# A change to a kernel

A Trainium2 kernel in raw Bass. Each change is traced through the code before it is run; then its result is given, and at the end why.

## The inputs

From the reference program:

~~~python
kernel_name = 'mk_gnn_resnorm_d4_gnn_r16_f1b5cd'
~~~

The reference program's inputs, by name, type and shape:

~~~text
x: float32 [6250, 160]
src: int32 [100000]
dst: int32 [100000]
edge_attr_16: float32 [100000, 16]
edge_attr_3: float32 [100000, 3]
edge_attr_4: float32 [100000, 4]
edge_attr_64: float32 [100000, 64]
node_vec1: float32 [6250, 1]
L0_gnn_gamma_s: float32 [64]
L0_gnn_beta_s: float32 [64]
L0_gnn_gamma_v: float32 [32]
L0_gnn_Ws_src: float32 [64, 64]
L0_gnn_Wv_src: float32 [32, 32]
L0_gnn_Ws_dst: float32 [64, 64]
L0_gnn_Wv_dst: float32 [32, 32]
L0_gnn_W_rbf: float32 [16, 224]
L0_gnn_W_alpha: float32 [96, 64]
L0_gnn_alpha_dot: float32 [1, 4, 16]
L0_gnn_Ws_val: float32 [96, 64]
L0_gnn_Wv_val: float32 [128, 32]
L0_gnn_Wg: float32 [64, 32]
L0_gnn_w2_ss: float32 [64]
L0_gnn_w2_sv: float32 [64]
L0_gnn_w2_vs: float32 [32]
L0_gnn_w2_vv0: float32 [32]
L0_gnn_w2_vv1: float32 [32]
L0_gnn_Ws_vlin: float32 [96, 64]
L0_gnn_Wv_vlin: float32 [128, 32]
L0_gnn_Wps: float32 [64, 64]
L0_gnn_Wpv: float32 [32, 32]
L1_gnn_W_skip0: float32 [64, 96]
L1_gnn_W_skip1: float32 [32, 32]
L1_gnn_W_nl0: float32 [64, 64]
L1_gnn_W_nl1: float32 [32, 32]
L1_gnn_W_fc1: float32 [64, 64]
L1_gnn_W_fc2: float32 [64, 224]
L1_gnn_W_out_s: float32 [96, 96]
L1_gnn_W_out_v: float32 [128, 32]
L2_gnn_Wfc1: float32 [16, 64]
L2_gnn_Wfc2: float32 [64, 192]
L2_gnn_Wsc0: float32 [64, 64]
L2_gnn_Wsc1: float32 [32, 32]
L2_gnn_Wl1_0: float32 [64, 64]
L2_gnn_Wl1_1: float32 [32, 32]
L2_gnn_Wl2_s: float32 [96, 64]
L2_gnn_Wl2_v: float32 [96, 32]
L2_gnn_Wa: float32 [96, 1]
L3_gnn_lin1_ws: float32 [64, 64]
L3_gnn_lin1_wv: float32 [32, 32]
L3_gnn_fc_w1: float32 [64, 64]
L3_gnn_fc_w2: float32 [64, 224]
L3_gnn_sc_ws: float32 [64, 96]
L3_gnn_sc_wv: float32 [32, 32]
L3_gnn_lin2_ws: float32 [96, 96]
L3_gnn_lin2_wv: float32 [128, 32]
~~~

## The kernel

This version passes the check below. Parts that the changes do not touch are left out, as marked.

~~~python
import concourse.bass as bass
from concourse import mybir
from contextlib import ExitStack
P = 128
G = 2
F = 160
CS, CV = 64, 32
EA16, EA64, EA3 = 10, 26, 90
RD, RS = EA3, 64 + 9
RH, TPW = 10, 544
NEG = 1.0e30
EPS = 1e-5
R3, R2 = 3.0 ** 0.5, 2.0 ** 0.5
class Sig:
    def __init__(self, handle, per):
        self.h, self.per, self.base, self.total, self.unroll = handle, per, 0, 0, 2
    def done(self, i, u, m=None):
        return i * (self.unroll * self.per) + (
            self.base + 4 * self.per + u * self.per + (self.per if m is None else m))
    def free(self, i, u, slots=2):
        return i * (self.unroll * self.per) + (
            self.base + 4 * self.per + u * self.per + self.per - slots * self.per)
# ... lines 23 to 25 left out
    def at(self, k):
        return k + self.base
# ... lines 28 to 33 left out
def build(nc, ins, out, N, E, CH):
    fp32, i32 = mybir.dt.float32, mybir.dt.int32
    ALU, ACT, AX = mybir.AluOpType, mybir.ActivationFunctionType, mybir.AxisListType
    IOff = bass.IndirectOffsetOnAxis
    NB, NBX, T, NP = sizes(N, E, CH)
# ... lines 39 to 42 left out
    with ctx:
        def sb(name, shape, dt=fp32):
            return ctx.enter_context(nc.sbuf_tensor(name, shape, dt))
# ... lines 46 to 60 left out
        def sig4(name, per=1, steps=0):
            return sig(name, per, steps, 4)
        def mark(name, total):
            if name not in known:
                known[name] = Mark(sem(name))
            known[name].base += known[name].total
            known[name].total = total
            return known[name]
        def start(eng):
            while fresh:
                s = fresh.pop()
                eng.sem_inc(s.h, 4 * s.per)
        QP = NP // 4
# ... lines 74 to 78 left out
        X = sb("X", [P, NBX, F])
# ... lines 80 to 82 left out
        iota1 = sb("iota1", [P, P])
# ... lines 84 to 89 left out
        w_specs = {
# ... lines 91 to 93 left out
            "svT": (64, 96), "ad": (P, 64),
# ... lines 95 to 101 left out
        W = {k: sb("w_" + k, list(s)) for k, s in w_specs.items()}
        rec = sb("rec", [P, 4, G, RH])
        efr = sb("efr", [P, 4, G * 64])
        gat = sb("gat", [P, 4, G, F])
        oh = sb("oh", [P, 4, G, P])
# ... lines 107 to 122 left out
        gatx = shared[:, 0:1792].rearrange("p (u g f) -> p u g f", u=4, g=G)
        cross = shared[:, 1792:1984].rearrange("p (g k c) -> p g k c", g=G, k=3)
        vy = shared[:, 2560:2560 + G * 288].rearrange("p (g m k c) -> p g m k c", g=G, m=3, k=3)
        msg = sb("msg", [P, 2, G, F])
# ... lines 127 to 133 stand in the diff
        mnew = sb("mnew", [P, 2, 4])
        mdiff = sb("mdiff", [P, 2, 4])
        msc = sb("msc", [P, 4, 4])
        dlt = sb("dlt", [P, 2, G, 4])
        pex = sb("pex", [P, 2, G, 4])
        vsv = sb("vsv", [P, 2, G, F])
        hw = sb("hw", [P, 2, G, 164])
# ... lines 141 to 143 left out
        tb = vsv.rearrange("p u g f -> p (u g) f")
# ... lines 145 to 148 left out
        y_s = hw[:, :, 0, 0:160]
        sgm = th[:, :, 0, :]
        BK = [ps(f"bank{k}") for k in range(8)]
# ... lines 152 to 206 left out
        A = ins
# ... lines 208 to 270 left out
        with nc.Block() as block:
            @block.sync
            def _(sp):
                sp.wait_ge(setup_zero, 1)
                sp.dma_start(X[:, :, :], A["x"].rearrange("(b p) f -> p b f", p=P)).then_inc(x_in, 16)
# ... lines 276 to 283 left out
            @block.vector
            def _(ve):
# ... lines 286 to 291 left out
                def scale(name, r0, r1, by):
                    nc.vector.tensor_scalar_mul(W[name][r0:r1, :], W[name][r0:r1, :], by).then_inc(wprep, 1)
                ve.wait_ge(weights_in, 16 * len(loads))
                scale("os1", 0, 96, 1 / 32)
                scale("ov1", 0, 64, R3 / 32)
                scale("ov1", 64, 96, 1 / 32)
                scale("ov1", 96, 128, R3 / R2 / 32)
                scale("ts2", 0, 64, 1 / 8)
                scale("tv2", 0, 96, 32 ** -0.5)
                scale("xs2", 0, 64, 1 / 8)
                scale("xv2", 0, 96, 32 ** -0.5)
                scale("os2", 0, 64, 96 ** -0.5 / 8)
                scale("os2", 64, 96, 96 ** -0.5 / 8 / R3)
# ... lines 305 to 322 left out
                nc.vector.tensor_copy(W["svT"][:, :], BK[0][0:64, 0:96]).then_inc(wprep, 1)
                nc.vector.tensor_copy(W["ad"][:, :], BK[1][:, 0:64]).then_inc(wprep, 1)
                nc.vector.tensor_copy(node_a[:, :], BK[3][:, 0:NBX]).then_inc(wprep, 1)
                ve.wait_ge(wpe, 2)
                nc.vector.tensor_copy(W["alpha0"][:, 128:160], BK[2][0:96, 0:32]).then_inc(wprep, 1)
# ... lines 328 to 330 left out
            def _(po):
                nc.gpsimd.memset(ident[:, :], 0.0).then_inc(ramp_done, 1)
                nc.gpsimd.memset(tril[:, :], 1.0).then_inc(ramp_done, 1)
                po.wait_ge(ramp_done, 2)
# ... lines 335 to 345 left out
            def _(pe):
# ... lines 347 to 352 left out
                nc.tensor.matmul(BK[1][:, 0:64], ones[0:1, :], W["adr"][:, :], start=True, stop=True).then_inc(wpe, 1)
# ... lines 354 to 370 left out
        pool_tick = sem("pool_tick")
# ... lines 372 to 378 left out
        def bucket_vector(ve, s):
            with ve.Fori(0, HB) as i:
                for u in range(2):
                    b = bass.ds(i * 2 + u, 1)
                    ve.wait_ge(added[s].h, added[s].free(i, u))
# ... lines 384 to 394 left out
            nc.vector.tensor_copy(tot, BK[7][:, 0:NBX]).then_inc(off_step, 1)
# ... lines 396 to 408 left out
            nc.vector.tensor_tensor(offp, offp, BK[7][:, 64:64 + NBX], ALU.add).then_inc(off_step, 1)
            ve.wait_ge(off_step, c + 9)
            ve.wait_ge(added[s].h, added[s].done(HB - 1, 1))
            with ve.Fori(0, HB) as i:
                for u in range(2):
                    b = bass.ds(i * 2 + u, 1)
                    ve.wait_ge(added2[s].h, added2[s].free(i, u))
                    nc.vector.tensor_scalar(eqb[:, u, :], blkf[s], bidx[:, b], offp[:, b],
                                            ALU.is_equal, ALU.mult).then_inc(shifted[s].h, 1)
# ... lines 418 to 437 left out
        def bucket_tensor(pe, s):
# ... lines 439 to 449 left out
            nc.tensor.matmul(BK[7][:, 64:64 + NBX], tril[:, :], cnt, start=True, stop=True).then_inc(off_step, 1)
# ... lines 451 to 455 left out
        with nc.Block() as block:
# ... lines 457 to 478 left out
            def _(po):
                for s in range(2):
                    po.wait_ge(keys_split, 8)
# ... lines 482 to 508 left out
        def first_vector(ve):
            def stats(b):
                if b >= 2:
                    ve.wait_ge(first_gathered.h, first_gathered.at(b - 1))
                nc.vector.bn_stats(bn6[:, b % 2, :], X[:, b, 0:64]).then_inc(first_seen.h, 1)
# ... lines 514 to 543 left out
        def first_scalar(ac):
# ... lines 545 to 549 left out
            def copies(b):
# ... lines 551 to 556 left out
                nc.scalar.activation(xT[0:96, u, 128:256], first_pT[u][0:96, 128:256], ACT.Copy,
                                     scale=W["gam_v"][:, :]).then_inc(first_rowsT.h, 1)
            def rows_out(b):
# ... lines 560 to 562 left out
                nc.scalar.activation(tb[:, b % 4, :], first_pM[b % 2][:, 0:160], ACT.Copy).then_inc(first_tb_ready.h, 1)
# ... lines 564 to 608 left out
        with nc.Block() as block:
            @block.sync
            def _(sp):
                start(sp)
                def attr(i, u, first):
                    if not first:
                        sp.wait_ge(placed[u], i * (16 * CH))
                        sp.sem_inc(sp_tick, 1)
# ... lines 617 to 629 left out
            def _(ve):
# ... lines 631 to 637 left out
                nc.vector.reduce_sum(norms[:, 0, :], sq3, AX.X).then_inc(unit_step, 1)
# ... lines 639 to 656 left out
            def _(po):
                with po.Fori(0, NCH // 2) as i:
                    for u in range(2):
                        po.wait_ge(attr_in[u], i * 32 + 32)
                        po.sem_inc(pool_tick, 1)
# ... lines 662 to 666 left out
                for u in range(2):
                    po.wait_ge(placed[u], (NCH // 2) * 16 * CH)
# ... lines 669 to 679 left out
        def product_scalar(i, u, s, slot, L):
            t = tp[:, slot]
            for g in range(G):
                for k in range(3):
                    lo = 96 + L.vs * k
                    last = nc.scalar.activation(t[:, g, lo:lo + 64], s[:, g, :], ACT.Copy,
                                                scale=rec[:, u % 4, g, L.y + k:L.y + k + 1])
            return last
        def product_vector(ve, L, i, u, sv, w, y0, slot, pooled, part1, part2, sv_ready, axes_done):
# ... lines 689 to 695 left out
            if w is not None:
                ve.wait_ge(axes_done.h, axes_done.free(i, u, 1))
# ... lines 698 to 747 left out
        def load_records(sp, L, i, u, done):
            lo, w = L.head
            sp.dma_start(rec[:, u, :, 0:w], L.records[i, u, :, :, lo:lo + w]).then_inc(done, 16)
            sp.dma_start(efr[:, u, 0:G * L.efw].rearrange("p (g f) -> p g f", g=G),
                         L.records[i, u, :, :, L.ef:L.ef + L.efw]).then_inc(done, 16)
        def edge_loop(L):
            rec_in = [mark(f"rec_in{u}", 32 * QP) for u in range(4)]
# ... lines 755 to 767 left out
            summed = sig4("summed", 1, NP)
# ... lines 769 to 773 left out
            pE, pH, ramp = BK[0][:, 0:128], BK[0][:, 128:256], BK[1][:, 0:P]
            pW, pS = [BK[2], BK[3]], [BK[4], BK[5]]
# ... lines 776 to 783 left out
            with nc.Block() as block:
                @block.sync
                def _(sp):
                    start(sp)
                    def records(i, u, first=False):
                        if not first:
                            sp.wait_ge(tp_ready.h, tp_ready.free(i, u, 4))
                            sp.sem_inc(sp_tick, 1)
                            sp.wait_ge(axes_done.h, axes_done.free(i, u, 4))
                            sp.sem_inc(sp_tick, 1)
# ... lines 794 to 800 left out
                def _(po):
                    if L.n == 2:
                        nc.gpsimd.memset(tp[:, :, :, 64 + 384:64 + 385], 1.0).then_inc(zeroed.h, 1)
                    def gather(i, u):
                        po.wait_ge(rec_in[u].h, rec_in[u].at(i * 32 + 32))
                        po.sem_inc(pool_tick, 1)
                        po.wait_ge(tp_ready.h, tp_ready.free(i, u, 4))
                        po.sem_inc(pool_tick, 1)
# ... lines 809 to 817 left out
                def _(ac):
                    def features(i, u):
                        ac.wait_ge(ef_t.h, ef_t.done(i, u))
                        nc.scalar.activation(efT[0:EW, u % 2, :], pE[0:EW, :], ACT.Copy).then_inc(ef_ready.h, 1)
                    def activated(i, u):
                        ac.wait_ge(hid.h, hid.done(i, u))
                        func, by = {1: (ACT.Relu, 1.0), 2: (ACT.Silu, 0.25), 3: (ACT.Silu, 0.125)}[L.n]
                        nc.scalar.activation(hT[:, u % 2, :], pH, func, scale=by).then_inc(hid_ready.h, 1)
                    def scaled(i, u):
                        ac.wait_ge(w_ready.h, w_ready.done(i, u))
                        for g in range(G):
                            c = slice(224 * g + 64, 224 * g + 160)
                            done = nc.scalar.activation(pW[u % 2][:, c], pW[u % 2][:, c], ACT.Copy,
                                                        scale=rec[:, u % 4, g, L.y0:L.y0 + 1])
                        done.then_inc(w_scaled.h, 1)
                    def axes(i, u):
                        ac.wait_ge(sv_ready.h, sv_ready.done(i, u))
                        t = tp[:, u % 2]
                        for g in range(G):
                            for k in range(3):
                                lo = 64 + 96 + VS * k
                                done = nc.scalar.activation(t[:, g, lo:lo + 64], t[:, g, 0:64], ACT.Copy,
                                                            scale=rec[:, u, g, L.y + k:L.y + k + 1])
# ... lines 841 to 859 left out
                def _(pe):
                    def transposed(i, u, first=False):
                        pe.wait_ge(rec_in[u].h, rec_in[u].at(i * 32 + 32))
                        if not first:
                            pe.wait_ge(hid_ready.h, hid_ready.free(i, u, 1))
# ... lines 865 to 869 left out
                    def weights(i, u):
                        pe.wait_ge(hid_ready.h, hid_ready.done(i, u))
                        pe.wait_ge(tp_ready.h, tp_ready.free(i, u))
                        nc.tensor.matmul(pW[u % 2][:, 0:448], hT[:, u % 2, :], fc2[:, :], start=True, stop=True)\
                            .then_inc(w_ready.h, 1)
                    def sums(i, u, g):
                        if g == 0:
                            pe.wait_ge(tp_ready.h, tp_ready.done(i, u))
                            pe.wait_ge(axes_done.h, axes_done.done(i, u))
                            pe.wait_ge(kept.h, kept.free(i, u))
                        done = nc.tensor.matmul(pS[u % 2][:, 0:TW], oh[:, u, g, :], tp[:, u % 2, g, 64:64 + TW],
                                                start=g == 0, stop=g == G - 1)
                        if g == G - 1:
                            done.then_inc(summed.h, 1)
# ... lines 884 to 903 left out
                def _(ve):
                    nc.vector.tensor_copy(ramp, iota1[:, :]).then_inc(zeroed.h, 1)
# ... lines 906 to 909 left out
                    def product(i, u, ahead):
# ... lines 911 to 915 left out
                        ve.wait_ge(rec_in[u].h, rec_in[u].at(i * 32 + 32))
                        ve.wait_ge(gat_in[u].h, gat_in[u].at(i * 32 + 32))
                        ve.wait_ge(summed.h, summed.free(i, u))
# ... lines 919 to 949 left out
                    def block_of(i, u):
                        return ve.value_load(L.blocks[0:1, bass.ds(i * 4 + u, 1)], min_val=0, max_val=NB - 1)
                    def keep(i, u, b):
                        ve.wait_ge(summed.h, summed.done(i, u))
                        row = acc[:, bass.ds(b, 1), :].rearrange("p o f -> p (o f)")
                        ve.wait_ge(kept.h, kept.free(i, u, 1))
                        nc.vector.tensor_tensor(row, row, pS[u % 2][:, 0:TW], ALU.add).then_inc(kept.h, 1)
# ... lines 957 to 959 left out
                    for u in range(2, 4):
                        product(0, u, (0, u - 2, block_of(0, u - 2))).then_inc(tp_ready.h, 1)
                    with ve.Fori(1, QP) as i:
                        for u in range(4):
                            back = (i - 1, u + 2) if u < 2 else (i, u - 2)
                            product(i, u, (*back, block_of(*back))).then_inc(tp_ready.h, 1)
# ... lines 966 to 968 left out
        def node_pass(n):
# ... lines 970 to 975 left out
            gated = mark("gated_out", NB if n in (1, 3) else 0)
# ... lines 977 to 998 left out
            with nc.Block() as block:
                @block.vector
                def _(ve):
# ... lines 1002 to 1025 left out
                    def gate(b):
# ... lines 1027 to 1040 left out
                        ve.wait_ge(gated.h, gated.at(b + 1))
# ... lines 1042 to 1067 left out
                    def stats(b):
# ... lines 1069 to 1071 left out
                        nc.vector.bn_stats(bn6[:, b % 2, :], X[:, b, :]).then_inc(seen.h, 1)
# ... lines 1073 to 1098 left out
                @block.tensor
                def _(pe):
                    def turn(b):
# ... lines 1102 to 1111 left out
                        nc.tensor.transpose(pX_[u][0:96, 0:128], X[:, b, 0:96], ident[:, :])
                        nc.tensor.transpose(pX_[u][0:96, 128:256], X[:, b, 64:160], ident[:, :])
# ... lines 1114 to 1151 left out
                    def turn_normed(b):
# ... lines 1153 to 1155 left out
                        nc.tensor.transpose(pT[0:96, 0:128], X[:, b, 0:96], ident[:, :])
                        nc.tensor.transpose(pT[0:96, 128:256], X[:, b, 64:160], ident[:, :])\
# ... lines 1158 to 1172 left out
                @block.scalar
                def _(ac):
                    def gates(b):
                        ac.wait_ge(made.h, made.at(b + 1))
                        if n == 3:
                            ac.wait_ge(prepared.h, prepared.at(1))
                        if b >= 2:
                            ac.wait_ge(y_made.h, y_made.at(b - 1))
                        by = half_a[:, b:b + 1] if n == 3 else 0.5
                        nc.scalar.activation(sgm[:, b % 2, :], pO[b % 2][:, 0:96], ACT.Tanh, scale=by)\
                            .then_inc(gated.h, 1)
                    def copies(b):
# ... lines 1185 to 1188 left out
                        if n == 0:
                            nc.scalar.activation(xT[0:80, u, :], pX_[u][0:80, 0:256], ACT.Copy).then_inc(copied.h, 1)
                        else:
                            nc.scalar.activation(xT[0:96, u, :], pX_[u][0:96, 0:256], ACT.Copy)
                            nc.scalar.activation(aT[0:VS, u, :], pA[u][0:VS, :], ACT.Copy).then_inc(copied.h, 1)
                    def copies_normed(b):
# ... lines 1195 to 1198 left out
                        nc.scalar.activation(xnT[0:96, u, :], pT[0:96, 0:256], ACT.Copy).then_inc(rowsT.h, 1)
                    def rows_out(b):
# ... lines 1201 to 1204 left out
                        nc.scalar.activation(tb[:, b % 4, :], pM[:, 0:160], ACT.Copy, scale=by).then_inc(tb_ready.h, 1)
# ... lines 1206 to 1210 left out
                    for k in range(NB + D + 4):
                        if n in (1, 3) and 0 <= k - 1 < NB:
                            gates(k - 1)
# ... lines 1214 to 1221 left out
                @block.sync
                def _(sp):
                    start(sp)
                    if final:
                        for lo in range(0, NB, 7):
# ... lines 1227 to 1229 left out
                            if full > lo:
                                sp.dma_start(out[lo * P:full * P, :].rearrange("(b p) f -> p b f", p=P),
                                             X[:, lo:full, :]).then_inc(out_done, 16)
                            if hi == NB:
                                sp.dma_start(out[(NB - 1) * P:N, :], X[0:LAST, NB - 1, :]).then_inc(out_done, 16)
# ... lines 1235 to 1244 left out
        def layer0_edges(L):
            rec_in = [mark(f"rec_in{u}", 32 * QP) for u in range(4)]
            gat_in = [mark(f"gat_in{u}", 32 * QP) for u in range(4)]
            pooled1, pooled2 = sig4("pooled", 1, NP), sig4("pooled2", 1, NP)
            oh_ready = sig4("oh_ready", 1, NP)
# ... lines 1250 to 1259 left out
            part1b, part2b, tp2_ready = sig4("part1b", 1, NP), sig4("part2b", 1, NP), sig4("tp2_ready", 1, NP)
            t1, t1c = sig4("t1", 2, NP), sig4("t1c", 2, NP)
            t2, t2c = sig4("t2", 2, NP), sig4("t2c", 2, NP)
            val_ready = sig4("val_ready", 1, NP)
# ... lines 1264 to 1270 stand in the diff
            m_step, mnew_ready = sig4("m_step", 1, NP), sig4("mnew_ready", 1, NP)
            msc_ready = sig4("msc_ready", 1, NP)
            mg_ready = sig4("mg_ready", 1, NP)
            dlt_ready = sig4("dlt_ready", 1, NP)
            pex_ready = sig4("pex_ready", 1, NP)
            h_ready = sig4("h_ready", 1, NP)
            hw_ready = sig4("hw_ready", 1, NP)
# ... lines 1278 to 1284 stand in the diff
            extras_q = extras.rearrange("p (i c) r -> p i c r", c=4)
            srow_i = srow.bitcast(i32)
            acc = ACC[:, 0:NBX * 164].rearrange("p (b f) -> p b f", b=NBX)
# ... lines 1288 to 1294 stand in the diff
            def flat(a):
                return a.rearrange("p o f -> p (o f)")
            def pipeline(eng, step, early=None):
                for j in range(4):
# ... lines 1299 to 1310 left out
            def block_of(eng, i, u):
                return bass.ds(eng.value_load(L.blocks[0:1, bass.ds(i * 4 + u, 1)], min_val=0, max_val=NB - 1), 1)
            with nc.Block() as block:
                @block.sync
                def _(sp):
                    start(sp)
                    def records(i, u, first=False):
                        if not first:
                            sp.wait_ge(tp2_ready.h, tp2_ready.free(i, u, 4))
                            sp.sem_inc(sp_tick, 1)
                            sp.wait_ge(axes2.h, axes2.free(i, u, 4))
                            sp.sem_inc(sp_tick, 1)
                        load_records(sp, L, i, u, rec_in[u].h)
                    def src_rows(i, h, first=False):
                        if not first:
                            sp.wait_ge(src_placed[h], i * 64)
                            sp.sem_inc(sp_tick, 1)
                        sp.dma_start(srow[:, h, :, 0:65], attrs_q[:, i, h, :, EA64 - 1:EA3]).then_inc(src_rows_in[h], 16)
                        held = extras_q[:, bass.ds(i * 2 + h, 1)].rearrange("p o c r -> p (o c) r")
                        sp.dma_start(srow[:, h, :, 65:68], held[:, :, 0:3]).then_inc(src_rows_in[h], 16)
                        sp.dma_start(srow[:, h, :, 68:74], held).then_inc(src_rows_in[h], 16)
# ... lines 1332 to 1343 left out
                @block.gpsimd
                def _(po):
                    def scatter(i, u):
                        h = u // 2
                        if u % 2 == 0:
                            po.wait_ge(src_rows_in[h], i * 48 + 48)
                            po.sem_inc(pool_tick, 1)
# ... lines 1351 to 1355 left out
                    def gather(i, u):
                        s4 = u % 4
                        po.wait_ge(rec_in[s4].h, rec_in[s4].at(i * 32 + 32))
                        po.sem_inc(pool_tick, 1)
                        po.wait_ge(msg_ready.h, msg_ready.free(i, u, 4))
                        po.sem_inc(pool_tick, 1)
                        for g in range(G):
                            nc.gpsimd.indirect_dma_start(
                                out=gat[:, s4, g, :], out_offset=None, in_=tables[0][:, :],
                                in_offset=IOff(ap=rec[:, s4, g, 1:2].bitcast(i32), axis=0))\
                                .then_inc(gat_in[s4].h, 16)
                    def part(i, u, sv, ready, used, slot, pooled):
                        po.wait_ge(ready.h, ready.done(i, u))
                        po.sem_inc(pool_tick, 1)
# ... lines 1370 to 1377 stand in the diff
                            gather(*a)
                        if c:
                            part(*c, vsv[:, c[1] % 2], gated, tp2_ready, 1, pooled2)
# ... lines 1381 to 1383 left out
                    pipeline(po, step, scattering)
                    for h in range(2):
                        po.wait_ge(src_placed[h], SQ * 64)
                @block.scalar
                def _(ac):
                    def copy_product(i, u, turned_, copied_, read, into):
                        ac.wait_ge(read.h, read.free(i, u, 1))
                        for g in range(G):
                            ac.wait_ge(turned_.h, turned_.done(i, u, g + 1))
                            nc.scalar.activation(into[:, g, :], pT[g][:, :], ACT.Copy).then_inc(copied_.h, 1)
                    def step(at):
# ... lines 1395 to 1397 left out
                        if a:
                            ac.wait_ge(turned.h, turned.done(*a))
                            nc.scalar.activation(efT[0:32, a[1] % 2, :], pE[0:32, 0:128], ACT.Copy)
                            ac.wait_ge(mg_ready.h, mg_ready.free(*a, 4))
                            nc.scalar.activation(ohT[:, a[1] % 4].rearrange("p g e -> p (g e)"), pE[:, 128:384],
                                                 ACT.Copy).then_inc(copied.h, 1)
# ... lines 1404 to 1406 left out
                        if d:
                            ac.wait_ge(dlt_ready.h, dlt_ready.done(*d))
                            ac.wait_ge(hw_ready.h, hw_ready.free(*d))
                            nc.scalar.activation(pex[:, d[1] % 2], dlt[:, d[1] % 2], ACT.Exp)\
                                .then_inc(pex_ready.h, 1)
                            ac.wait_ge(mnew_ready.h, mnew_ready.done(*d))
                            ac.wait_ge(scaled.h, scaled.free(*d, 4))
                            nc.scalar.activation(msc[:, d[1] % 4], mdiff[:, d[1] % 2], ACT.Exp)\
                                .then_inc(msc_ready.h, 1)
                        if b:
# ... lines 1417 to 1423 stand in the diff
                            last.then_inc(xm0_ready.h, 1)
                            ac.wait_ge(squashed.h, squashed.done(*c))
                            ac.wait_ge(t2.h, t2.free(*c, 1))
                            product_scalar(*c, vsv[:, c[1] % 2, :, 0:64], 1, L).then_inc(axes2.h, 1)
                        if b:
                            ac.wait_ge(xm_ready.h, xm_ready.free(*b))
                            nc.scalar.activation(mb[:, b[1] % 2], oh[:, b[1] % 4], ACT.Copy, bias=-NEG, scale=NEG)\
                                .then_inc(minus_ready.h, 1)
                        if b:
                            s2 = b[1] % 2
# ... lines 1434 to 1441 stand in the diff
                            nc.scalar.activation(vsv[:, s2, :, 0:64], th[:, s2, :, 0:64], ACT.Copy,
                                                 bias=0.5, scale=0.5)
                            nc.scalar.activation(th2[:, :, 64:96], th[:, s2, :, 64:96], ACT.Copy,
                                                 bias=0.5, scale=0.5).then_inc(squashed.h, 1)
                    pipeline(ac, step)
                @block.tensor
                def _(pe):
# ... lines 1449 to 1459 left out
                    def logits_turned(i, u):
                        pe.wait_ge(xm_ready.h, xm_ready.done(i, u))
                        pe.wait_ge(top.h, top.free(i, u, 1))
# ... lines 1463 to 1465 left out
                    def step(at):
                        a, b, c, d, e = at
                        if e:
                            pe.wait_ge(hw_ready.h, hw_ready.done(*e))
                            pe.wait_ge(kept.h, kept.free(*e, 1))
                            for g in range(G):
                                last = nc.tensor.matmul(pS, oh[:, e[1] % 4, g, :], hw[:, e[1] % 2, g, :],
                                                        start=g == 0, stop=g == G - 1)
                            last.then_inc(summed.h, 1)
                        if d:
                            product_turned(*d, 1, tp2_ready, axes2, t2, t1c, c)
                            pe.wait_ge(mnew_ready.h, mnew_ready.done(*d))
                            for g in range(G):
                                last = nc.tensor.matmul(pG[:, 4 * g:4 * g + 4], ohT[:, d[1] % 4, g, :],
                                                        mnew[:, d[1] % 2, :], start=True, stop=True)
                            last.then_inc(mg_ready.h, 1)
                        if a:
                            s4 = a[1] % 4
                            pe.wait_ge(rec_in[s4].h, rec_in[s4].at(a[0] * 32 + 32))
                            pe.wait_ge(oh_ready.h, oh_ready.done(*a))
                            pe.wait_ge(copied.h, copied.free(*a, 1))
                            nc.tensor.transpose(pE[0:32, 0:128], efr[:, s4, 0:G * L.efw], ident[:, :])
                            for g in range(G):
                                last = nc.tensor.transpose(pE[:, 128 + 128 * g:256 + 128 * g], oh[:, s4, g, :],
                                                           ident[:, :])
                            last.then_inc(turned.h, 1)
                        if d:
                            pe.wait_ge(dlt_ready.h, dlt_ready.done(*d))
                            for g in range(G):
                                pe.wait_ge(t2c.h, t2c.done(*d, g + 1))
                                hd = pHv[:, g, :].rearrange("p (h f) -> p h f", h=4)
# ... lines 1497 to 1505 left out
                        if a:
                            row = block_of(pe, *a)
                            pe.wait_ge(copied.h, copied.done(*a))
                            pe.wait_ge(msg_ready.h, msg_ready.free(*a, 1))
                            for g in range(G):
                                last = nc.tensor.matmul(pB[:, F * g:F * g + F], ohT[:, s4, g, :],
                                                        flat(TD[:, row, :]), start=True, stop=True)
                            last.then_inc(dst_ready.h, 1)
                            pe.wait_ge(tp1_ready.h, tp1_ready.free(*a, 1))
                            nc.tensor.matmul(pW[:, 0:448], efT[0:32, a[1] % 2, :], W["rbf0"][:, :],
                                             start=True, stop=True).then_inc(w_ready.h, 1)
                        if b:
                            pe.wait_ge(gated.h, gated.free(*b, 1))
                            pe.wait_ge(leak.h, leak.free(*b, 1))
# ... lines 1520 to 1529 left out
                            logits_turned(*c)
                    pipeline(pe, step)
                @block.vector
# ... lines 1533 to 1539 stand in the diff
                        nc.vector.tensor_tensor(msg[:, u % 2], gat[:, u % 4], pB[:, 0:320].rearrange(
                            "p (g f) -> p g f", g=G), ALU.add).then_inc(msg_ready.h, 1)
                    def distances(i, u):
                        ve.wait_ge(mg_ready.h, mg_ready.done(i, u))
# ... lines 1544 to 1569 stand in the diff
                                xm[:, 1, h, :], mb[:, u % 2, 1, :], a4[:, u % 2, 1, h:h + 1], xm[:, 0, h, :],
                                ALU.add, ALU.max)
                        last.then_inc(xm_ready.h, 1)
                    def highest(i, u):
                        ve.wait_ge(xm_t.h, xm_t.done(i, u))
                        nc.vector.reduce_max(tm[:, :], pX[:, :].rearrange("p (h e) -> p h e", h=4),
                                             AX.X).then_inc(top.h, 1)
                    def maxima(i, u, block):
                        mrow = flat(M[:, block, :])
                        ve.wait_ge(top.h, top.done(i, u))
                        ve.sem_inc(ve_tick, 1)
                        nc.vector.tensor_tensor(mnew[:, u % 2, :], mrow, tm[:, :], ALU.max).then_inc(m_step.h, 1)
# ... lines 1582 to 1598 stand in the diff
                            ve.wait_ge(h_ready.h, h_ready.done(*d))
                            ve.sem_inc(ve_tick, 1)
                        rowh = row.rearrange("p (h f) -> p h f", h=4)
                        ve.wait_ge(msc_ready.h, msc_ready.done(i, u))
                        ve.wait_ge(kept.h, kept.free(i, u, 1))
                        nc.vector.tensor_tensor(rowh, rowh, msc[:, u % 4, :].unsqueeze(2).to_broadcast([P, 4, 41]),
                                                ALU.mult).then_inc(scaled.h, 1)
                        ve.wait_ge(scaled.h, scaled.done(i, u))
                        ve.wait_ge(summed.h, summed.done(i, u))
                        nc.vector.tensor_tensor(row, row, pS, ALU.add).then_inc(kept.h, 1)
                    def weigh(i, u):
                        s2 = u % 2
# ... lines 1611 to 1637 stand in the diff
                            i, u = b
                            ve.wait_ge(msg_ready.h, msg_ready.done(i, u))
                            ve.wait_ge(w_ready.h, w_ready.done(i, u))
                            ve.wait_ge(t1.h, t1.free(i, u, 1))
                            product_vector(ve, L, i, u, msg[:, u % 2], pW[:, 0:448].rearrange(
                                "p (g f) -> p g f", g=G), rec[:, u % 4, :, 2:3], 0, pooled1, part1a, part2a,
                                           sv1_ready, axes1)\
                                .then_inc(tp1_ready.h, 1)
                        if c:
                            logits(*c)
                            gates(*c)
                        if e:
# ... lines 1650 to 1655 stand in the diff
                            ve.wait_ge(gated.h, gated.done(i, u))
# ... lines 1657 to 1662 stand in the diff
        node_pass(0)
        for k in range(1, 4):
            edge_loop(layer(k))
            node_pass(k)
# ... lines 1667 to 1709 left out
~~~

## The check

Each version is built for the chip and then run in the instruction-level simulator with its race detector on. The run must end, and the outputs must be finite and agree with the reference within bounds. A version can fail by a data race, a semaphore race, a deadlock, NaN or inf, wrong values, a read of memory that it has not written, or a refusal by the build. The simulator fills memory that was never written with NaN and refuses most reads of bytes that still belong to an earlier tile.

## Change 1, to the kernel above

~~~diff
--- before.py
+++ after.py
@@ -127,7 +127,6 @@
         th = sb("th", [P, 2, G, 96])
         th2 = sb("th2", [P, G, 96])
         la2 = sb("la2", [P, G, 64])
-        lk = sb("lk", [P, G, 64])
         la = sb("la", [P, G, 64])
         a4 = sb("a4", [P, 2, G, 4])
         tm = sb("tm", [P, 4])
@@ -1264,7 +1263,10 @@
             squashed = sig4("squashed", 1, NP)
             gate_step = sig4("gate_step", 1, NP)
             gated = sig4("gated_e", 1, NP)
-            leak = sig4("leak", 3, NP)
+            leak = sig4("leak", 1, NP)
+            bent = sig4("bent", 1, NP)
+            dotted = sig4("dotted", 1, NP)
+            logit_ready = sig4("logit_ready", 1, NP)
             xm_ready = sig4("xm_ready", 1, NP)
             xm_t = sig4("xm_t", 1, NP)
             top = sig4("top", 1, NP)
@@ -1278,7 +1280,7 @@
             summed = sig4("summed", 1, NP)
             scaled = sig4("scaled", 1, NP)
             kept = sig4("kept", 1, NP)
-            zeroed_acc = mark("sums_zeroed", 1)
+            zeroed_acc = mark("sums_zeroed", 2)
             src_rows_in = [sem(f"src_rows_in{h}") for h in range(2)]
             src_placed = [sem(f"src_placed{h}") for h in range(2)]
             SQ = T // 8
@@ -1288,7 +1290,7 @@
             M = ACC[:, 8200:8200 + NBX * 4].rearrange("p (b h) -> p b h", b=NBX)
             TD = ACC[:, 8400:8400 + NBX * F].rearrange("p (b f) -> p b f", b=NBX)
             pE, pW, pB, pT, pV, pX = BK[0], BK[1], BK[2], [BK[3], BK[4]], BK[5], BK[6]
-            pH, pG, pS = BK[7][:, 0:320], BK[7][:, 320:328], BK[7][:, 328:492]
+            pH, pG, pS = BK[7][:, 0:328], BK[7][:, 328:336], BK[7][:, 336:500]
             pVv = pV[:, :].rearrange("p (g f) -> p g f", g=G)
             pHv = pH.rearrange("p (g f) -> p g f", g=G)
             mT1, mT2 = mT, mTb
@@ -1370,8 +1372,34 @@
                         po.wait_ge(used.h, used.free(i, u, 1))
                         po.sem_inc(pool_tick, 1)
                         product_pool(L, sv, u % 4, slot).then_inc(pooled.h, 1)
+                    def one_hot(i, u):
+                        s4 = u % 4
+                        po.wait_ge(rec_in[s4].h, rec_in[s4].at(i * 32 + 32))
+                        po.sem_inc(pool_tick, 1)
+                        po.wait_ge(summed.h, summed.free(i, u, 4))
+                        po.sem_inc(pool_tick, 1)
+                        for g in range(G):
+                            last = nc.gpsimd.tensor_scalar(oh[:, s4, g, :], iota1[:, :], rec[:, s4, g, 0:1], None,
+                                                           ALU.is_equal)
+                        last.then_inc(oh_ready.h, 1)
+                    def along_dot(i, u):
+                        po.wait_ge(leak.h, leak.done(i, u))
+                        po.sem_inc(pool_tick, 1)
+                        po.wait_ge(logit_ready.h, logit_ready.free(i, u, 1))
+                        po.sem_inc(pool_tick, 1)
+                        nc.gpsimd.scalar_tensor_tensor(la2[:, :, :], la[:, :, :], 0.2, la[:, :, :],
+                                                       ALU.mult, ALU.max).then_inc(bent.h, 1)
+                        po.wait_ge(bent.h, bent.done(i, u))
+                        po.sem_inc(pool_tick, 1)
+                        nc.gpsimd.tensor_tensor(la2[:, :, :], la2[:, :, :],
+                                                W["ad"][:, :].unsqueeze(1).to_broadcast([P, G, 64]), ALU.mult)\
+                            .then_inc(dotted.h, 1)
                     def step(at):
                         a, b, c, d, e = at
+                        if c:
+                            along_dot(*c)
+                        if a:
+                            one_hot(*a)
                         if b:
                             part(*b, msg[:, b[1] % 2], msg_ready, tp1_ready, 0, pooled1)
                         if a:
@@ -1417,7 +1445,7 @@
                             copy_product(*b, t1, t1c, val_ready, mT1)
                         if c:
                             ac.wait_ge(minus_ready.h, minus_ready.done(*c))
-                            ac.wait_ge(leak.h, leak.done(*c))
+                            ac.wait_ge(logit_ready.h, logit_ready.done(*c))
                             for h in range(4):
                                 last = nc.scalar.activation(xm[:, 0, h, :], mb[:, c[1] % 2, 0, :], ACT.Identity,
                                                             bias=a4[:, c[1] % 2, 0, h:h + 1])
@@ -1434,8 +1462,9 @@
                             ac.wait_ge(val_ready.h, val_ready.done(*b))
                             nc.scalar.activation(th[:, s2], pVv[:, :, 64:160], ACT.Tanh, scale=0.5)\
                                 .then_inc(gate_step.h, 1)
-                            ac.wait_ge(leak.h, leak.free(*b, 1))
-                            nc.scalar.activation(lk[:, :, :], pVv[:, :, 0:64], ACT.Copy, scale=0.2)
+                            ac.wait_ge(dotted.h, dotted.free(*b, 1))
+                            nc.scalar.activation(la[:, :, :], pVv[:, :, 0:64], ACT.Copy)\
+                                .then_inc(leak.h, 1)
                             ac.wait_ge(gate_step.h, gate_step.done(*b))
                             ac.wait_ge(tp2_ready.h, tp2_ready.free(*b))
                             ac.wait_ge(gated.h, gated.free(*b, 1))
@@ -1533,7 +1562,8 @@
                 def _(ve):
                     nc.vector.memset(ACC[:, 0:8200], 0.0)
                     nc.vector.memset(ACC[:, 8200:8200 + NBX * 4], -NEG).then_inc(zeroed_acc.h, 1)
-                    ve.wait_ge(zeroed_acc.h, zeroed_acc.at(1))
+                    nc.vector.memset(pH, 1.0).then_inc(zeroed_acc.h, 1)
+                    ve.wait_ge(zeroed_acc.h, zeroed_acc.at(2))
                     def message(i, u):
                         ve.wait_ge(dst_ready.h, dst_ready.done(i, u))
                         ve.wait_ge(gat_in[u % 4].h, gat_in[u % 4].at((i + u // 4) * 32 + 32))
@@ -1544,26 +1574,19 @@
                         nc.vector.tensor_tensor(dlt[:, u % 2], a4[:, u % 2], pG.rearrange("p (g h) -> p g h", g=G),
                                                 ALU.subtract).then_inc(dlt_ready.h, 1)
                     def logits(i, u):
+                        ve.wait_ge(dotted.h, dotted.done(i, u))
+                        nc.vector.reduce_sum(a4[:, u % 2], la2[:, :, :].rearrange("p g (h d) -> p g h d", h=4), AX.X)\
+                            .then_inc(logit_ready.h, 1)
+                    def gates(i, u):
                         ve.wait_ge(squashed.h, squashed.done(i, u))
-                        nc.vector.tensor_tensor(la[:, :, :], pVv[:, :, 0:64], lk[:, :, :], ALU.max)\
-                            .then_inc(leak.h, 1)
-                        ve.wait_ge(leak.h, leak.done(i, u, 1))
-                        nc.vector.tensor_tensor(la2[:, :, :], la[:, :, :],
-                                                W["ad"][:, :].unsqueeze(1).to_broadcast([P, G, 64]), ALU.mult)\
-                            .then_inc(leak.h, 1)
-                        ve.wait_ge(leak.h, leak.done(i, u, 2))
-                        nc.vector.reduce_sum(a4[:, u % 2], la2[:, :, :].rearrange("p g (h d) -> p g h d", h=4), AX.X)\
-                            .then_inc(leak.h, 1)
-                    def gates(i, u):
-                        for g in range(G):
-                            last = nc.vector.tensor_tensor(
-                                vsv[:, u % 2, g, 64:160].rearrange("p (i c) -> p i c", i=3),
-                                pVv[:, g, 160:256].rearrange("p (i c) -> p i c", i=3),
-                                th2[:, g, 64:96].unsqueeze(1).to_broadcast([P, 3, 32]), ALU.mult)
-                        last.then_inc(gated.h, 1)
+                        nc.vector.tensor_tensor(
+                            vsv[:, u % 2, :, 64:160].rearrange("p g (i c) -> p g i c", i=3),
+                            pVv[:, :, 160:256].rearrange("p g (i c) -> p g i c", i=3),
+                            th2[:, :, 64:96].unsqueeze(2).to_broadcast([P, G, 3, 32]), ALU.mult)\
+                            .then_inc(gated.h, 1)
                     def spread(i, u):
                         ve.wait_ge(xm0_ready.h, xm0_ready.done(i, u))
-                        ve.wait_ge(leak.h, leak.done(i, u, 3))
+                        ve.wait_ge(logit_ready.h, logit_ready.done(i, u))
                         ve.wait_ge(xm_t.h, xm_t.free(i, u, 1))
                         for h in range(4):
                             last = nc.vector.scalar_tensor_tensor(
@@ -1582,17 +1605,10 @@
                         ve.wait_ge(m_step.h, m_step.done(i, u))
                         nc.vector.tensor_tensor(mdiff[:, u % 2, :], mrow, mnew[:, u % 2, :], ALU.subtract)\
                             .then_inc(mnew_ready.h, 1)
+                    def held(i, u, block):
                         ve.wait_ge(mnew_ready.h, mnew_ready.done(i, u))
                         ve.sem_inc(ve_tick, 1)
-                        nc.vector.tensor_copy(mrow, mnew[:, u % 2, :])
-                    def one_hot(i, u):
-                        s4 = u % 4
-                        ve.wait_ge(rec_in[s4].h, rec_in[s4].at(i * 32 + 32))
-                        ve.wait_ge(summed.h, summed.free(i, u, 4))
-                        for g in range(G):
-                            last = nc.vector.tensor_scalar(oh[:, s4, g, :], iota1[:, :], rec[:, s4, g, 0:1], None,
-                                                           ALU.is_equal)
-                        last.then_inc(oh_ready.h, 1)
+                        nc.vector.tensor_copy(flat(M[:, block, :]), mnew[:, u % 2, :])
                     def keep(i, u, block, d):
                         row = flat(acc[:, block, :])
                         if d:
@@ -1611,27 +1627,23 @@
                         ve.wait_ge(h_ready.h, h_ready.done(i, u))
                         ve.wait_ge(pex_ready.h, pex_ready.done(i, u))
                         ve.wait_ge(summed.h, summed.free(i, u))
-                        for g in range(G):
-                            hv = hw[:, s2, g, :].rearrange("p (h f) -> p h f", h=4)
-                            nc.vector.tensor_tensor(
-                                hv[:, :, 0:40], pHv[:, g, :].rearrange("p (h f) -> p h f", h=4),
-                                pex[:, s2, g, :].unsqueeze(2).to_broadcast([P, 4, 40]), ALU.mult)
-                        last = nc.vector.tensor_copy(
-                            hw[:, s2].rearrange("p g (h f) -> p g h f", h=4)[:, :, :, 40], pex[:, s2])
+                        last = nc.vector.tensor_tensor(
+                            hw[:, s2].rearrange("p g (h f) -> p g h f", h=4),
+                            pH.rearrange("p (g h f) -> p g h f", g=G, h=4),
+                            pex[:, s2].unsqueeze(3).to_broadcast([P, G, 4, 41]), ALU.mult)
                         last.then_inc(hw_ready.h, 1)
                     def step(at):
                         a, b, c, d, e = at
                         if d:
                             block_d = block_of(ve, *d)
                         if e:
-                            block_e = block_of(ve, *e)
+                            block_e = last_block[0] if last_block else block_of(ve, *e)
+                        last_block[:] = [block_d] if d and d[1] % 4 != 3 else []
                         if b:
                             message(*b)
                         if d:
                             highest(*d)
                             maxima(*d, block_d)
-                        if a:
-                            one_hot(*a)
                         if d:
                             distances(*d)
                         if b:
@@ -1650,6 +1662,7 @@
                             keep(*e, block_e, d)
                         if d:
                             weigh(*d)
+                            held(*d, block_d)
                         if c:
                             i, u = c
                             ve.wait_ge(t2.h, t2.free(i, u, 1))
@@ -1657,6 +1670,7 @@
                             product_vector(ve, L, i, u, vsv[:, u % 2], None, rec[:, u % 4, :, 2:3], 1, pooled2,
                                            part1b, part2b, None, None).then_inc(tp2_ready.h, 1)
                             spread(*c)
+                    last_block = []
                     pipeline(ve, step)
                     ve.wait_ge(kept.h, kept.done(QP - 1, 3))
         layer0_edges(layer(0))
~~~

### Trace

1. The diff, in order.
   - `lk` is dropped from SBUF.
   - `leak` goes from 3 to 1 per item. `bent`, `dotted` and `logit_ready` are new, one per item.
   - `sums_zeroed` total goes from 1 to 2.
   - BK[7] is recut: pH 0:328, pG 328:336, pS 336:500.
   - Pool gains `one_hot` (writes oh) and `along_dot` (reads la, writes la2).
   - ScalarE waits on `logit_ready` for xm, and copies pV into la.
   - VectorE memsets pH to 1.0; `logits` keeps only the reduce; `gates` is one instruction; `spread` waits on `logit_ready`.
   - The write to M becomes `held`, placed after `weigh`. VectorE `one_hot` goes. `weigh` is one multiply over 41 columns.
   - `block_e` may come from `last_block`.

2. Does BK[7] still fit, with its column of ones intact? 2·164 = 328, pG has 8 columns, pS has 164, and the end is 500 of 512. `pHv` per g is 164 = 4·41. `weigh` reads column 40 of each head, which `memset(pH, 1.0)` fills. The PE lines writing `hd` are left out; the old head was 40 wide. The Trainium skill's PSUM page says `first_mm` clears bits and not data, so columns a matmul does not name keep 1.0. The memset precedes the first PE write: the PE pG matmul waits on `mnew_ready`, which comes later on VectorE. `zeroed_acc.at(2)` matches its two increments.

3. Do the counts of the new signals hold? With start credit 4, item n has done = base+n+5 and free(…,1) = base+n+4. For item 0, `dotted.free` is 4, met by the credit; for item 5 it is 9, met once items 0..4 are dotted. `leak.done` for item 0 is 5, met by ScalarE's one increment. The credits come through `start(sp)`. These counts agree.

4. Can la or la2 be overwritten early? ScalarE writes la for b after `dotted.free(*b, 1)`. Pool increments `dotted` after waiting on `bent.done`, so the reader of la has ended. Pool writes la2 for c after `logit_ready.free(i, u, 1)`, the end of the previous reduce. The in-place multiply waits on `bent`. `W["ad"]` is [P, 64] SBUF broadcast to [P, G, 64]. All Pool operands are SBUF, so the ban on PSUM is met. Whether the builder accepts `scalar_tensor_tensor` on Pool the Trainium skill does not say.

5. Are the pV readers ordered? For an item ScalarE runs tanh, la copy, vsv, th2 with `squashed`; `gates` waits on `squashed.done`. The PE rewrites pV after `gated.free(*b,1)` and `leak.free(*b,1)`. ScalarE is strict FIFO by the skill's PSUM page, so the two engines do not read BK[5] together.

6. oh moved to Pool: does any reader lose its order? The PE waits on `oh_ready.done`, then increments `turned`. ScalarE waits on `turned` before its later mb read of oh. For reuse, Pool waits on `summed.free(i,u,4)`. That sum follows `hw_ready` from VectorE, which earlier waited on `xm0_ready`, after mb. The rec reload waits on `tp2_ready`, and VectorE reaches it after `dst_ready`, which follows `oh_ready`. Ordered on both sides.

7. Does Pool's new head of step lock up? `along_dot(c)` needs `leak` for c, made by ScalarE one step earlier as b, and the previous item's logits, one step earlier too. `one_hot(a)` needs the sum of a-4, which the PE issues first in its step from `hw_ready(e)`. No cycle.

8. M: `maxima` reads M, and `held` writes it after `weigh`. The next `maxima` waits on `top.done`, incremented by a VectorE instruction queued after `held`. `mnew` is held until then and has two slots. This one is clean.

9. `gates` writes [P, G, 3, 32] from pV columns 160:256, 96 = 3·32, with th2 broadcast along i: the same values. `weigh` puts pex·1.0 into column 40: same value as the old copy.

10. Which steps share a block value? The new lines:
    `block_e = last_block[0] if last_block else block_of(ve, *e)` and
    `last_block[:] = [block_d] if d and d[1] % 4 != 3 else []`.
    The list is Python state at trace time, while a Fori body is traced once and run many times. Reuse must therefore stop at the edge of the body.

11. Which u has d at that edge? Most of the body of `pipeline` is left out, but the distances follow from printed code. `one_hot(a)` waits for the sum of a-4, while the sum of e opens the PE step and feeds it, so e cannot trail by more than four. b follows a: old VectorE ran `message(b)` before `one_hot(a)`, and `message` needs the oh of b. c follows b: ScalarE's c section waits on `squashed` before its b section makes it. d follows c, since `highest(d)` precedes `logits(c)`. e is the former d. So the distances are 0, 1, 2, 3, 4.

12. Where does a start? `gather(a)` waits on `rec_in[s4].at(i * 32 + 32)` with no `u // 4` term, so a keeps u in 0..3 with its own i. `message` for b needs `(i + u // 4)`, as b can leave that range. With the printed `for j in range(4)`, a is (i, j), and d has u % 4 = (j-3) % 4: 1, 2, 3, 0 for j = 0..3.

13. Run the reuse. Prologue j=3: d is item 0, 0 % 4 != 3, so `last_block` holds the value loaded for item 0. Body j=0 is traced next: e takes that prologue value with no load. Body j=1 and j=2 reuse the body's own loads. At j=2, d has u % 4 = 3 and the list is emptied; j=3 reloads. At j=3 d has 0, and the list is filled again just as the body ends.

14. Does it matter at run time? Trip i=1, j=0: e is item 4-4 = 0, right. Trip i=2, j=0: e is item 4, but the traced operand is still item 0's value. `keep` then multiplies `acc[:, block]` by msc of item 4 and adds item 4's pS into item 0's block. The last trip, i = QP-1, does this for item 4(QP-2). Every item 4, 8, 12, … up to 4(QP-2) whose block differs from item 0's lands in the wrong row, and item 0's block is rescaled by foreign factors. A node's first visit has mdiff near -1e30, so msc = 0 wipes that row on the node's partition.

15. Could a race or NaN come first? The rows are initialised, on one engine, behind `kept` and `scaled` waits, so the access stays legal and ordered. Affected denominators lose parts of their sums; a zero one is possible, but the normalising lines are left out.

16. Weighing: buffers, banks and new signals close. The reuse of `block_e` across the loop edge is met on every schedule from the second trip on, and predicts finite sums in wrong rows. What remains uncertain is the unprinted `pipeline` body and builder support for the Pool instruction. The forecast is wrong values.

Verdict before the run: it gives wrong values (chance of passing: 21 in 100).

### Result

The version was refused by the build.

~~~text
ValueError: I-3327: Engine Pool is invalid for TensorScalarPtr instruction. Must be DVE. A scalar_tensor_tensor runs only on the Vector engine (DVE), and the compiler refuses the program. Use nc.vector.scalar_tensor_tensor
  line 1301, in pipeline: (early or step)([(0, j - d) if j >= d else None for d in range(5)])
  line 1410, in scattering: step(at)
  line 1400, in step: along_dot(*c)
  line 1390, in along_dot: nc.gpsimd.scalar_tensor_tensor(la2[:, :, :], la[:, :, :], 0.2, la[:, :, :],
~~~

## Trying a fix

I-3327 refuses `scalar_tensor_tensor` on Pool, named as a TensorScalarPtr instruction that must run on DVE. `pipeline` calls `scattering`, `step`, then `along_dot(*c)`, where the change put `nc.gpsimd.scalar_tensor_tensor(la2, la, 0.2, la, mult, max)`. One repair is to supply max(0.2·la, la) on Pool through other instructions: a `tensor_scalar` multiply and a `tensor_tensor` max, with a counted wait between. This keeps the dot on Pool; moving it to VectorE would undo that aim. No other printed Pool line uses the refused call. The refusal also hid steps 13 and 14: line 1301 gives d = (0, 0) at j=3, so `!= 3` carries item 0's block into the body. Emptying the list at `d[1] % 4 == 0` cuts reuse where, likely, every loop edge falls.

~~~diff
--- before.py
+++ after.py
@@ -1265,5 +1265,5 @@
             gated = sig4("gated_e", 1, NP)
             leak = sig4("leak", 1, NP)
-            bent = sig4("bent", 1, NP)
+            bent = sig4("bent", 2, NP)
             dotted = sig4("dotted", 1, NP)
             logit_ready = sig4("logit_ready", 1, NP)
@@ -1388,6 +1388,10 @@
                         po.wait_ge(logit_ready.h, logit_ready.free(i, u, 1))
                         po.sem_inc(pool_tick, 1)
-                        nc.gpsimd.scalar_tensor_tensor(la2[:, :, :], la[:, :, :], 0.2, la[:, :, :],
-                                                       ALU.mult, ALU.max).then_inc(bent.h, 1)
+                        nc.gpsimd.tensor_scalar(la2[:, :, :], la[:, :, :], 0.2, None,
+                                                ALU.mult).then_inc(bent.h, 1)
+                        po.wait_ge(bent.h, bent.done(i, u, 1))
+                        po.sem_inc(pool_tick, 1)
+                        nc.gpsimd.tensor_tensor(la2[:, :, :], la2[:, :, :], la[:, :, :], ALU.max)\
+                            .then_inc(bent.h, 1)
                         po.wait_ge(bent.h, bent.done(i, u))
                         po.sem_inc(pool_tick, 1)
@@ -1639,5 +1643,5 @@
                         if e:
                             block_e = last_block[0] if last_block else block_of(ve, *e)
-                        last_block[:] = [block_d] if d and d[1] % 4 != 3 else []
+                        last_block[:] = [block_d] if d and d[1] % 4 != 0 else []
                         if b:
                             message(*b)
~~~

`bent` now counts two per item: the max waits for the first, the product for both, and `dotted` still follows the last read of `la`. No SBUF is added. The block list is empty on entering the body and again after j=3, so each trip loads before it reuses. The risks are Pool's acceptance of a tensor max, the left-out body of `pipeline`, and left-out PE writes into the recut `pH`. A pass is more likely than not. Chance of passing: 70 in 100.

The patched version was refused by the build.

~~~text
AssertionError: tensor_tensor on nc.gpsimd: max with in0 dt.float32, in1 dt.float32 and out dt.float32 has no Pool-engine datapath: with a floating-point out the Pool engine runs only pow, or add, subtract and mult on floating-point inputs (neuron-cc: NCC_IBIR766 "the Pool engine only supports pow/add/subtract/mult for float TensorTensor", or NCC_IXCG966 / NCC_IXCG083 when in0 is a 32- or 64-bit integer); use nc.vector.tensor_tensor
  line 1301, in pipeline: (early or step)([(0, j - d) if j >= d else None for d in range(5)])
  line 1414, in scattering: step(at)
  line 1404, in step: along_dot(*c)
  line 1394, in along_dot: nc.gpsimd.tensor_tensor(la2[:, :, :], la2[:, :, :], la[:, :, :], ALU.max)\
~~~

### A second try, on top of the first

The refused `scalar_tensor_tensor` is gone, but the first patch fell short. It put `tensor_tensor` with `ALU.max` on `nc.gpsimd`, and the new message says that Pool has no datapath for max with `dt.float32` in0, in1 and out. For floating-point out it runs pow, or add, subtract and mult on floating-point inputs. The repair must therefore form the leaky value without a floating-point `tensor_tensor` max on Pool. It equals 0.2·x + relu(0.8·x): for x above zero the parts sum to x, otherwise 0.2·x remains. ScalarE already reads `pVv` for `la`, and this kernel already uses `ACT.Relu` with a scale. It can write both parts; Pool then adds and multiplies. Since ScalarE now writes `la2`, it must wait for the previous reduce through `logit_ready`.

~~~diff
--- before.py
+++ after.py
@@ -1265,5 +1265,5 @@
             gated = sig4("gated_e", 1, NP)
             leak = sig4("leak", 1, NP)
-            bent = sig4("bent", 2, NP)
+            bent = sig4("bent", 1, NP)
             dotted = sig4("dotted", 1, NP)
             logit_ready = sig4("logit_ready", 1, NP)
@@ -1388,9 +1388,5 @@
                         po.wait_ge(logit_ready.h, logit_ready.free(i, u, 1))
                         po.sem_inc(pool_tick, 1)
-                        nc.gpsimd.tensor_scalar(la2[:, :, :], la[:, :, :], 0.2, None,
-                                                ALU.mult).then_inc(bent.h, 1)
-                        po.wait_ge(bent.h, bent.done(i, u, 1))
-                        po.sem_inc(pool_tick, 1)
-                        nc.gpsimd.tensor_tensor(la2[:, :, :], la2[:, :, :], la[:, :, :], ALU.max)\
+                        nc.gpsimd.tensor_tensor(la2[:, :, :], la2[:, :, :], la[:, :, :], ALU.add)\
                             .then_inc(bent.h, 1)
                         po.wait_ge(bent.h, bent.done(i, u))
@@ -1468,5 +1464,7 @@
                                 .then_inc(gate_step.h, 1)
                             ac.wait_ge(dotted.h, dotted.free(*b, 1))
-                            nc.scalar.activation(la[:, :, :], pVv[:, :, 0:64], ACT.Copy)\
+                            ac.wait_ge(logit_ready.h, logit_ready.free(*b, 1))
+                            nc.scalar.activation(la[:, :, :], pVv[:, :, 0:64], ACT.Copy, scale=0.2)
+                            nc.scalar.activation(la2[:, :, :], pVv[:, :, 0:64], ACT.Relu, scale=0.8)\
                                 .then_inc(leak.h, 1)
                             ac.wait_ge(gate_step.h, gate_step.done(*b))
~~~

Add and mult are both in the message's list, and both operands are float32 in SBUF. `leak` is raised by the later ScalarE write, and `bent` counts one per item again. The new ScalarE wait asks for the item that its c section already awaited as `logit_ready.done(*c)`, so it adds no cycle. Rounding differs slightly from max. The left-out PE writes into `pH` and the `pipeline` body remain the risk. Chance of passing: 72 in 100.

The patched version passed the check.

The run confirms that the build accepts the Pool add and multiply and that the values agree; the patched version was not run on a chip. The patch cures the fault. It gives up the bend on Pool: ScalarE now makes both parts, and Pool only adds and multiplies. The new ScalarE wait takes no freedom from the `la` copy, since the c section earlier in the same step already waits for the same count of `logit_ready`. No run tested the `last_block` hunk alone, and its loop edge is a guess at the left-out `pipeline` body.

## Why change 1 failed

The messages give two rules for Pool: `scalar_tensor_tensor` belongs to the Vector engine alone, and a floating-point `tensor_tensor` has no max there. The first refusal hid nothing about the second in change 1, whose own Pool `tensor_tensor` is a multiply; the max came with the first try. Before the change the maximum was a plain `nc.vector.tensor_tensor` of `pVv` and `lk`, so neither rule applied.

On a chip. The build refuses this version, so no program exists and nothing reaches a chip.

The trace in hindsight. Step 4 met the fatal line and left open whether the builder accepts `scalar_tensor_tensor` on Pool. Having checked only that the operands lie in SBUF, it moved on. Step 16 then ranked a run-time fault above an open build question, although a refusal comes before any run. The printed code gave a hint: the use in `spread` is on `nc.vector`. The rule itself comes from the message.

Steps 10 to 14 look sound, though no run tested them alone. The traceback confirms the distances 0 to 4. The patched version empties the list where d has u % 4 = 0, so that j = 0 loads its own block; that it passes does not prove the old condition wrong.

To carry over. When a change moves work from VectorE to Pool, check each instruction kind, its operation and its dtype for legality on Pool, not just where its operands lie: here `scalar_tensor_tensor` is Vector only, and a float `tensor_tensor` was refused with max but accepted with add and mult. Rank an unresolved build question ahead of any run-time fault.
